# A change to a kernel

A Trainium2 kernel in Tile for eight cores. Each change is traced through the code before it is run; then its result is given, and at the end why.

## The inputs

From the reference program:

~~~python
kernel_name = 'mk_sandwich_d1_jaxref_r2_320b6b'
~~~

The reference program's inputs, by name, type and shape, before any split over the cores:

~~~text
L0_attn_x: bfloat16 [8, 1024, 512]
L0_attn_Wq: bfloat16 [512, 512]
L0_attn_bq: bfloat16 [512]
L0_attn_Wk: bfloat16 [512, 512]
L0_attn_bk: bfloat16 [512]
L0_attn_Wv: bfloat16 [512, 512]
L0_attn_bv: bfloat16 [512]
L0_attn_Wo: bfloat16 [512, 512]
L0_attn_bo: bfloat16 [512]
L0_ffn_weight: bfloat16 [512, 512]
~~~

## The kernel

This version passes the check below.

~~~python
import ml_dtypes
import numpy as np
import concourse.bass as bass
import concourse.tile as tile
from concourse import mybir
from concourse.libnrt import (
    PhysicalAddress,
    get_dma_mask_from_physical,
    logical_to_physical_core_id,
)
DT = mybir.dt
A = mybir.AluOpType
AF = mybir.ActivationFunctionType
AX = mybir.AxisListType
F32, BF, FP = DT.float32, DT.bfloat16, DT.float16
D, T, NT, NH = 512, 1024, 8, 16
EPS = 1e-5
QS = float(1.0 / np.sqrt(32.0))
MAGIC = 1536.0
def input_shard_spec():
    return {"L0_attn_x": (("core_a", "core_b", "hbm"), None, None)}
def _hadamard():
    h = np.array([[1.0]])
    while h.shape[0] < D:
        h = np.block([[h, h], [h, -h]])
    return h
def _bf_consts():
    ident = np.eye(128)
    had = _hadamard().reshape(4, 128, D).transpose(1, 0, 2).reshape(128, 4 * D)
    sel = np.zeros((128, 128))
    sel[0:2, :] = 1.0
    p, q = np.arange(128)[:, None], np.arange(64)[None, :]
    even = np.where(p < 64, (p <= q), True).astype(np.float64)
    first = np.where(p < 64, (p <= q), False).astype(np.float64)
    odd = np.where(p >= 64, (p - 64 <= q), True).astype(np.float64)
    m0 = np.concatenate([first, odd] + [even, odd] * 3, axis=1)
    m1 = np.concatenate([even, odd] * 4, axis=1)
    return np.concatenate([ident, sel, m0, m1, had], axis=1).astype(ml_dtypes.bfloat16)
def _f_consts():
    p = np.arange(128, dtype=np.float64)
    c = np.zeros((128, 8), np.float32)
    c[:, 0] = np.where(p < 64, p - 32, p - 160)
    c[:, 1] = p - 96
    c[:, 2] = EPS
    c[:, 3] = -MAGIC
    c[:, 4] = np.log(1e-5 * np.sqrt(512.0))
    c[:, 5] = MAGIC
    return c
def kernel(tc: tile.TileContext, ins: dict, outs: list) -> None:
    nc = tc.nc
    v, g_, a, pe, sp = nc.vector, nc.gpsimd, nc.scalar, nc.tensor, nc.sync
    out = outs[0]
    x = ins["L0_attn_x"][0].rearrange("(t p) d -> p t d", p=128)
    cb = nc.inline_tensor(_bf_consts(), name="cbf")
    cf = nc.inline_tensor(_f_consts(), name="cf32")
    with (
        tc.tile_pool(name="w", bufs=1) as w,
        tc.tile_pool(name="k", bufs=3) as k,
        tc.tile_pool(name="pss", bufs=2, space=bass.MemoryType.PSUM) as pss,
        tc.tile_pool(name="psm", bufs=4, space=bass.MemoryType.PSUM) as psm,
    ):
        def ps(shape, dt=F32, name="m"):
            return psm.tile(shape, dt, name=name, tag="m")
        recv = [w.tile([128, 7, D], BF, name=f"recv{t}") for t in range(NT)]
        res = [w.tile([128, D], BF, name=f"res{t}") for t in range(NT)]
        with tc.collective(
            replica_groups=[list(range(8))], shared_outs=[r[:] for r in recv], sems=NT
        ) as cc:
            a.preload_act_table_set("natural_log_exp_and_others")
            cbt = w.tile([128, 256 + 1024 + 4 * D], BF, name="cbt")
            cft = w.tile([128, 8], F32, name="cft")
            xs = [w.tile([128, 2, D], BF, name=f"x{i}") for i in range(4)]
            W = {n: k.tile([128, 4, D], BF, name="W" + n, tag="Wn", bufs=4) for n in "qkvof"}
            dram = {n: ins[f] for n, f in dict(q="L0_attn_Wq", k="L0_attn_Wk", v="L0_attn_Wv", o="L0_attn_Wo", f="L0_ffn_weight").items()}
            bcol = {n: w.tile([128, 4], BF, name="b" + n) for n in "qkv"}
            bo0 = w.tile([128, D], BF, name="bo0")
            def wload(n, eng):
                eng.dma_start(out=W[n][:], in_=dram[n].rearrange("(a p) i -> p a i", p=128))
            sp.dma_start(out=xs[0][:], in_=x[:, 0:2, :])
            a.dma_start(out=cbt[:, 0:256], in_=cb[:, 0:256])
            wload("q", sp)
            a.dma_start(out=cft[:], in_=cf[:, :])
            sp.dma_start(out=xs[1][:], in_=x[:, 2:4, :])
            wload("k", sp)
            wload("v", sp)
            sp.dma_start(out=xs[2][:], in_=x[:, 4:6, :])
            sp.dma_start(out=xs[3][:], in_=x[:, 6:8, :])
            for n in "qkv":
                sp.dma_start(out=bcol[n][:], in_=ins["L0_attn_b" + n].rearrange("(c p) -> p c", p=128))
            sp.dma_start(out=cbt[:, 256:], in_=cb[:, 256:])
            wload("o", sp)
            wload("f", sp)
            g_.memset(bo0[:], 0.0)
            sp.dma_start(out=bo0[0:1, :], in_=ins["L0_attn_bo"][None, :])
            identb = cbt[:, 0:128]
            sel = cbt[:, 128:256]
            msk = [cbt[:, 256:768], cbt[:, 768:1280]]
            had = cbt[:, 1280:].rearrange("p (c d) -> p c d", c=4)
            identh = w.tile([128, 128], FP, name="identh")
            v.tensor_copy(identh[:], identb)
            bE, bO, cEps, cNM, cLF, cM = (cft[:, i : i + 1] for i in range(6))
            WT = {n: w.tile([128, 4, D], BF if n in "qkvf" else FP, name="WT" + n) for n in "qkvof"}
            def wtrans(src, c2, name):
                p_ = ps([128, 2, D], BF, name="wtp")
                for j in range(2):
                    for o in range(4):
                        pe.transpose(p_[:, j, o * 128 : o * 128 + 128], src[:, o, (2 * c2 + j) * 128 : (2 * c2 + j) * 128 + 128], identb)
                return p_
            def wprep(n, engs):
                for c2 in range(2):
                    p_ = wtrans(W[n], c2, n)
                    if engs[c2] == "a":
                        a.copy(WT[n][:, 2 * c2 : 2 * c2 + 2, :], p_[:])
                    else:
                        v.tensor_copy(WT[n][:, 2 * c2 : 2 * c2 + 2, :], p_[:])
            def center(n, src):
                st = k.tile([128, 4, 6], F32, name="cst")
                mv = k.tile([128, 4, 2], F32, name="cmv")
                for c2 in range(2):
                    p_ = wtrans(src, c2, n)
                    for j in range(2):
                        c = 2 * c2 + j
                        v.bn_stats(st[:, c, :], p_[:, j, :])
                        v.bn_aggr(mv[:, c, :], st[:, c, :])
                        v.tensor_scalar(WT[n][:, c, :], p_[:, j, :], mv[:, c, 0:1], None, A.subtract)
            mv = w.tile([128, NT, 2], F32, name="mv1")
            lnv = w.tile([128, NT], F32, name="lnv")
            r1 = w.tile([128, NT], F32, name="r1")
            lnr1 = w.tile([128, NT], F32, name="lnr1")
            sgx = w.tile([128, NT], F32, name="sgx")
            e1 = w.tile([128, NT], F32, name="e1")
            xn = [w.tile([128, D], FP, name=f"xn{t}") for t in range(NT)]
            xT = [w.tile([128, 4, 512], FP, name=f"xT{h}") for h in range(2)]
            def ln1(i):
                sl = slice(2 * i, 2 * i + 2)
                for t in (2 * i, 2 * i + 1):
                    st = k.tile([128, 6], F32, name="st1")
                    v.bn_stats(st[:], xs[i][:, t % 2, :])
                    v.bn_aggr(mv[:, t, :], st[:])
                a.activation(lnv[:, sl], mv[:, sl, 1], AF.Ln, bias=cEps)
                a.activation(r1[:, sl], lnv[:, sl], AF.Exp, scale=-0.5)
                for t in (2 * i, 2 * i + 1):
                    v.tensor_scalar(xn[t][:], xs[i][:, t % 2, :], mv[:, t, 0:1], r1[:, t : t + 1], A.subtract, A.mult)
                    p_ = ps([128, 4, 128], FP, name="xtp")
                    for c in range(4):
                        pe.transpose(p_[:, c, :], xn[t][:, c * 128 : c * 128 + 128], identh[:])
                    dst = xT[t // 4][:, :, (t % 4) * 128 : (t % 4) * 128 + 128]
                    if t % 2:
                        v.tensor_copy(dst, p_[:])
                    else:
                        a.copy(dst, p_[:])
                a.activation(sgx[:, sl], lnv[:, sl], AF.Exp, scale=0.5)
                g_.tensor_scalar(lnr1[:, sl], lnv[:, sl], -0.5, None, A.mult)
                g_.tensor_tensor(e1[:, sl], r1[:, sl], r1[:, sl], A.mult)
                g_.tensor_scalar(e1[:, sl], e1[:, sl], EPS, None, A.mult)
            bqs = w.tile([128, 4], F32, name="bqs")
            bkf = w.tile([128, 4], F32, name="bkf")
            QT = [[w.tile([128, 512], FP, name=f"QT{g}{h}") for h in range(2)] for g in range(4)]
            KT = [[w.tile([128, 4, 128], FP, name=f"KT{g}{h}") for h in range(2)] for g in range(4)]
            KR = [[w.tile([128, 4, 128], FP, name=f"KR{g}{h}") for h in range(2)] for g in range(4)]
            V1 = [w.tile([128, NH, 33], FP, name=f"V1{t}") for t in range(NT)]
            V2 = [w.tile([128, NH, 33], FP, name=f"V2{t}") for t in range(NT)]
            def biases():
                v.tensor_scalar(bqs[:], bcol["q"][:], QS, None, A.mult)
                v.tensor_copy(bkf[:], bcol["k"][:])
                for t in range(NT):
                    g_.memset(V1[t][:, :, 32:33], 1.0)
                g_.memset(V2[0][64:128, :, :], 0.0)
                for g in range(4):
                    g_.memset(KR[g][0][:, 0, 64:128], 0.0)
            def qk(g, h):
                q_ = ps([128, 512])
                for c in range(4):
                    pe.matmul(q_[:], WT["q"][:, c, g * 128 : g * 128 + 128], xT[h][:, c, :], start=c == 0, stop=c == 3)
                a.activation(QT[g][h][:], q_[:], AF.Identity, bias=bqs[:, g : g + 1], scale=QS)
                k_ = ps([128, 4, 128])
                for c in range(4):
                    pe.matmul(k_[:].rearrange("p a b -> p (a b)"), WT["k"][:, c, g * 128 : g * 128 + 128], xT[h][:, c, :], start=c == 0, stop=c == 3)
                a.activation(KT[g][h][:], k_[:], AF.Identity, bias=bkf[:, g : g + 1])
                v.tensor_copy(KR[g][h][:, :, 0:64], KT[g][h][:, :, 0:64])
                v.tensor_copy(KR[g][h][:, 1:4, 64:128], KT[g][h][:, 0:3, 64:128])
                if h == 1:
                    v.tensor_copy(KR[g][1][:, 0, 64:128], KT[g][0][:, 3, 64:128])
            def vproj(t):
                p_ = ps([128, 512])
                for c in range(4):
                    pe.matmul(p_[:], xT[t // 4][:, c, (t % 4) * 128 : (t % 4) * 128 + 128], WT["v"][:, c, :], start=c == 0, stop=c == 3)
                v.tensor_copy(V1[t][:, :, 0:32], p_[:].rearrange("p (h d) -> p h d", h=NH))
                v.tensor_copy(V2[t][0:64, :, :], V1[t][0:64, :, :])
                if t + 1 < NT:
                    v.tensor_copy(V2[t + 1][64:128, :, :], V1[t][64:128, :, :])
            On = [w.tile([128, 4, D], FP, name=f"On{h}") for h in range(2)]
            def att(g, h, pr):
                s = pss.tile([128, 2, 4, 2, 64], F32, name="s")
                for i in range(2):
                    r = slice(32 * (2 * pr + i), 32 * (2 * pr + i) + 32)
                    for qb in range(8):
                        kk = KT if qb % 2 else KR
                        pe.matmul(s[:, i, qb // 2, qb % 2, :], kk[g][h][r, qb // 2, :], QT[g][h][r, qb * 64 : qb * 64 + 64], start=True, stop=True)
                P = k.tile([128, 2, 4, 2, 64], BF, name="P")
                a.activation(P[:, :, :, 0, :], s[:, :, :, 0, :], AF.Exp, bias=bE)
                a.activation(P[:, :, :, 1, :], s[:, :, :, 1, :], AF.Exp, bias=bO)
                Pf = P[:].rearrange("p i m e q -> p i (m e q)")
                eng = g_ if pr == 0 else v
                eng.tensor_tensor(Pf, Pf, msk[h].unsqueeze(1).broadcast_to([128, 2, 512]), A.mult)
                o = ps([128, 4, 2, 33])
                for qb in range(8):
                    for i in range(2):
                        hd = 4 * g + 2 * pr + i
                        m = 4 * h + qb // 2
                        vv = V1 if qb % 2 else V2
                        e = qb % 2
                        pe.matmul(o[64 * e : 64 * e + 64, qb // 2, i, :], P[:, i, qb // 2, e, :], vv[m][:, hd, :], start=True, stop=True)
                rd = k.tile([128, 4, 2], F32, name="rd")
                v.reciprocal(rd[:], o[:, :, :, 32])
                h0 = (4 * g + 2 * pr) * 32
                dst = On[h][:, :, h0 : h0 + 64].rearrange("p t (i d) -> p t i d", i=2)
                v.tensor_tensor(dst, o[:, :, :, 0:32], rd[:].unsqueeze(3).broadcast_to([128, 4, 2, 32]), A.mult)
            brow = w.tile([128, D], FP, name="brow")
            def bias_row():
                bvb = k.tile([128, 4, 128], BF, name="bvb", tag="u", bufs=2)
                v.tensor_copy(bvb[:], bcol["v"][:].unsqueeze(2).broadcast_to([128, 4, 128]))
                p_ = ps([128, D])
                for c in range(4):
                    pe.matmul(p_[:], bvb[:, c, :], WT["o"][:, c, :], start=c == 0, stop=False)
                pe.matmul(p_[:], sel, bo0[:], start=False, stop=True)
                st = k.tile([128, 6], F32, name="stb")
                m_ = k.tile([128, 2], F32, name="mvb")
                v.bn_stats(st[:], p_[:])
                v.bn_aggr(m_[:], st[:])
                full = w.tile([128, D], F32, name="bfull")
                hi = k.tile([128, D], FP, name="bhi", tag="u", bufs=2)
                v.tensor_scalar(full[:], p_[:], m_[:, 0:1], None, A.subtract)
                v.tensor_copy(hi[:], full[:])
                v.tensor_tensor(brow[:], full[:], hi[:], A.subtract)
                v.tensor_copy(brow[0:1, :], hi[0:1, :])
            def tern():
                sc = w.tile([128, 4], F32, name="sc")
                th = w.tile([128, 4], F32, name="th")
                nth = w.tile([128, 4], F32, name="nth")
                tt = k.tile([128, 4, D], BF, name="tt", tag="Wn", bufs=4)
                v.tensor_reduce(sc[:], W["f"][:], AX.X, A.add, apply_absolute_value=True)
                v.tensor_scalar(sc[:], sc[:], 1.0 / D, 1e-5, A.mult, A.max)
                v.tensor_scalar(th[:], sc[:], 0.5, None, A.mult)
                v.tensor_scalar(nth[:], sc[:], -0.5, None, A.mult)
                for o in range(4):
                    u = k.tile([128, D], BF, name="u", tag="u", bufs=2)
                    v.tensor_scalar(u[:], W["f"][:, o, :], nth[:, o : o + 1], sc[:, o : o + 1], A.is_lt, A.mult)
                    v.tensor_scalar(tt[:, o, :], W["f"][:, o, :], th[:, o : o + 1], sc[:, o : o + 1], A.is_gt, A.mult)
                    v.tensor_tensor(tt[:, o, :], tt[:, o, :], u[:], A.subtract)
                center("f", tt)
            def tail(t):
                h, tl = t // 4, t % 4
                p_ = ps([128, 4, 128], FP, name="otp")
                for c in range(4):
                    pe.transpose(p_[:, c, :], On[h][:, tl, c * 128 : c * 128 + 128], identh[:])
                OT = k.tile([128, 4, 128], FP, name="OT", tag="T3", bufs=4)
                a.copy(OT[:], p_[:])
                y = ps([128, D])
                pe.matmul(y[:], sel, brow[:], start=True, stop=False)
                for c in range(4):
                    pe.matmul(y[:], OT[:, c, :], WT["o"][:, c, :], start=False, stop=c == 3)
                junk = k.tile([128, D], BF, name="junk", tag="junk", bufs=2)
                s1 = k.tile([128, 8], F32, name="s1")
                a.activation(junk[:], y[:], AF.Square, accum_out=s1[:, 0:1])
                a.activation(s1[:, 1:2], s1[:, 0:1], AF.Ln, bias=cEps, scale=1.0 / D)
                a.activation(s1[:, 2:3], s1[:, 1:2], AF.Exp, bias=lnr1[:, t : t + 1], scale=-0.5)
                xm = k.tile([128, D], FP, name="xm")
                v.scalar_tensor_tensor(xm[:], y[:], s1[:, 2:3], xn[t][:], A.mult, A.add)
                p_ = ps([128, 4, 128], FP, name="xmp")
                for c in range(4):
                    pe.transpose(p_[:, c, :], xm[:, c * 128 : c * 128 + 128], identh[:])
                xmT = k.tile([128, 4, 128], FP, name="xmT", tag="T3", bufs=4)
                v.tensor_copy(xmT[:], p_[:])
                junk2 = k.tile([128, D], BF, name="junk2", tag="junk", bufs=2)
                a.activation(junk2[:], xm[:], AF.Square, accum_out=s1[:, 3:4])
                w_ = k.tile([128, 8], F32, name="w_")
                v.tensor_scalar(w_[:, 0:1], s1[:, 3:4], 1.0 / D, e1[:, t : t + 1], A.mult, A.add)
                a.activation(s1[:, 4:5], w_[:, 0:1], AF.Ln)
                a.activation(s1[:, 5:6], s1[:, 4:5], AF.Exp, bias=cLF, scale=0.5)
                xh = ps([128, D])
                for c in range(4):
                    pe.matmul(xh[:], xmT[:, c, :], had[:, c, :], start=c == 0, stop=c == 3)
                v.tensor_reduce(w_[:, 1:2], xh[:], AX.X, A.max, apply_absolute_value=True)
                v.tensor_scalar(w_[:, 2:3], w_[:, 1:2], s1[:, 5:6], 1.0 / 7.0, A.max, A.mult)
                v.reciprocal(w_[:, 3:4], w_[:, 2:3])
                qm = k.tile([128, D], FP, name="qm")
                v.tensor_scalar(qm[:], xh[:], w_[:, 3:4], MAGIC, A.mult, A.add)
                v.tensor_scalar(w_[:, 4:5], w_[:, 3:4], w_[:, 3:4], EPS * D, A.mult, A.mult)
                v.tensor_scalar(w_[:, 5:6], w_[:, 4:5], w_[:, 0:1], None, A.mult)
                x1 = k.tile([128, D], FP, name="x1")
                v.tensor_scalar(x1[:], xm[:], sgx[:, t : t + 1], mv[:, t, 0:1], A.mult, A.add)
                p_ = ps([128, 4, 128], FP, name="qp")
                for c in range(4):
                    pe.transpose(p_[:, c, :], qm[:, c * 128 : c * 128 + 128], identh[:])
                qT = k.tile([128, 4, 128], FP, name="qT", tag="T3", bufs=4)
                v.tensor_scalar(qT[:], p_[:], -MAGIC, 7.0, A.add, A.min)
                f = ps([128, D])
                for c in range(4):
                    pe.matmul(f[:], qT[:, c, :], WT["f"][:, c, :], start=c == 0, stop=c == 3)
                junk3 = k.tile([128, D], BF, name="junk3", tag="junk", bufs=2)
                a.activation(junk3[:], f[:], AF.Square, accum_out=s1[:, 6:7])
                s2 = k.tile([128, 2], F32, name="s2")
                a.activation(s2[:, 0:1], s1[:, 6:7], AF.Ln, bias=w_[:, 5:6], scale=1.0 / D)
                a.activation(s2[:, 1:2], s2[:, 0:1], AF.Exp, scale=-0.5)
                v.scalar_tensor_tensor(res[t][:], f[:], s2[:, 1:2], x1[:], A.mult, A.add)
            wprep("q", "av")
            ln1(0)
            ln1(1)
            wprep("k", "av")
            biases()
            for g in range(4):
                qk(g, 0)
            wprep("v", "av")
            for t in range(4):
                vproj(t)
            ln1(2)
            ln1(3)
            for g in range(4):
                for pr in range(2):
                    att(g, 0, pr)
            for g in range(4):
                qk(g, 1)
            for t in range(4, 8):
                vproj(t)
            center("o", W["o"])
            bias_row()
            for g in range(4):
                for pr in range(2):
                    att(g, 1, pr)
            tern()
            for t in range(NT):
                tail(t)
            def routes(arm):
                lg = arm.logical
                base = lg - lg % 8
                phys = [logical_to_physical_core_id(base + r, arm.node_id_4) for r in range(8)]
                return lg % 8, phys
            for arm in tc.SwitchCoreId([mybir.EngineType.Pool, mybir.EngineType.SP], n=256):
                rank, phys = routes(arm)
                if rank:
                    root = PhysicalAddress.from_phys(phys[0], node_id=arm.node_id_4)
                    mask = get_dma_mask_from_physical(phys[rank], phys[0])
                    for t in range(NT):
                        cc.remote_dma(
                            recv[t][:, rank - 1, :],
                            res[t][:],
                            remote_sem=cc.sems[t],
                            pid=root.pnc,
                            routing_id=root.rid,
                            dma_engine_mask=mask,
                        )
                else:
                    cc.wait_entry_barrier(synchronizes=[r[:] for r in recv])
                    inc = sum(get_dma_mask_from_physical(phys[r], phys[0]).bit_count() for r in range(1, 8))
                    for t in range(NT):
                        sp.dma_start(out=out[0, t * 128 : t * 128 + 128, :], in_=res[t][:])
                        cc.wait_inc(cc.sems[t], inc, acquire=[recv[t][:]])
                        sp.dma_start(
                            out=out[1:8, t * 128 : t * 128 + 128, :].rearrange("r p d -> p r d"),
                            in_=recv[t][:],
                        )
~~~

## The check

Each version is built for the chip and then run in the instruction-level simulator with its race detector on. The run must end, and the outputs must be finite and agree with the reference within bounds. A version can fail by a data race, a semaphore race, a deadlock, NaN or inf, wrong values, a read of memory that it has not written, or a refusal by the build. The simulator fills memory that was never written with NaN and refuses most reads of bytes that still belong to an earlier tile. Tile gives a tile its slot at its first write; tiles of one tag take their slots in the order in which the code first writes them, while other ready work may be reordered; a deadlock over slots is found when the kernel is built. The race detector takes semaphore waits and drains, with what follows from them, as order. Queue order serves between TensorE's matmuls and transposes, except in the row-tile case below; on another engine it does not order a compute instruction's write after an earlier compute instruction's read, whatever the distance. It also counts as data races, when nothing orders them, two engines on one PSUM bank and 32-partition quadrant, reads included; two matmuls from different row tiles of one tiling mode into one bank and quadrant; and two Pool instructions in which different Q7 cores both read or both write the same 16 partitions, the cores being counted from each operand's start partition. A wait on an engine's compute instruction covers its earlier compute instructions. Most reads of SBUF or PSUM bytes last written under another tensor's name are refused, padding included.

## Change 1, to the kernel above

~~~diff
--- before.py
+++ after.py
@@ -56,20 +56,19 @@
     with (
         tc.tile_pool(name="w", bufs=1) as w,
         tc.tile_pool(name="k", bufs=3) as k,
-        tc.tile_pool(name="pss", bufs=2, space=bass.MemoryType.PSUM) as pss,
-        tc.tile_pool(name="psm", bufs=4, space=bass.MemoryType.PSUM) as psm,
+        tc.tile_pool(name="pss", bufs=3, space=bass.MemoryType.PSUM) as pss,
+        tc.tile_pool(name="psm", bufs=5, space=bass.MemoryType.PSUM) as psm,
     ):
         def ps(shape, dt=F32, name="m"):
             return psm.tile(shape, dt, name=name, tag="m")
         recv = [w.tile([128, 7, D], BF, name=f"recv{t}") for t in range(NT)]
-        res = [w.tile([128, D], BF, name=f"res{t}") for t in range(NT)]
         with tc.collective(
             replica_groups=[list(range(8))], shared_outs=[r[:] for r in recv], sems=NT
         ) as cc:
             a.preload_act_table_set("natural_log_exp_and_others")
             cbt = w.tile([128, 256 + 1024 + 4 * D], BF, name="cbt")
             cft = w.tile([128, 8], F32, name="cft")
-            xs = [w.tile([128, 2, D], BF, name=f"x{i}") for i in range(4)]
+            xs = [w.tile([128, 2, D], BF, name=f"x{i}", tag="xr", bufs=4) for i in range(4)]
             W = {n: k.tile([128, 4, D], BF, name="W" + n, tag="Wn", bufs=4) for n in "qkvof"}
             dram = {n: ins[f] for n, f in dict(q="L0_attn_Wq", k="L0_attn_Wk", v="L0_attn_Wv", o="L0_attn_Wo", f="L0_ffn_weight").items()}
             bcol = {n: w.tile([128, 4], BF, name="b" + n) for n in "qkv"}
@@ -113,16 +112,21 @@
                         a.copy(WT[n][:, 2 * c2 : 2 * c2 + 2, :], p_[:])
                     else:
                         v.tensor_copy(WT[n][:, 2 * c2 : 2 * c2 + 2, :], p_[:])
+            negc = w.tile([128, D], BF, name="negc")
+            g_.memset(negc[:], -1.0 / D)
             def center(n, src):
-                st = k.tile([128, 4, 6], F32, name="cst")
-                mv = k.tile([128, 4, 2], F32, name="cmv")
-                for c2 in range(2):
-                    p_ = wtrans(src, c2, n)
-                    for j in range(2):
-                        c = 2 * c2 + j
-                        v.bn_stats(st[:, c, :], p_[:, j, :])
-                        v.bn_aggr(mv[:, c, :], st[:, c, :])
-                        v.tensor_scalar(WT[n][:, c, :], p_[:, j, :], mv[:, c, 0:1], None, A.subtract)
+                sm = k.tile([128, D], FP, name="sm", tag="sm", bufs=2)
+                g_.tensor_tensor(sm[:], src[:, 0, :], src[:, 1, :], A.add)
+                g_.tensor_tensor(sm[:], sm[:], src[:, 2, :], A.add)
+                g_.tensor_tensor(sm[:], sm[:], src[:, 3, :], A.add)
+                for c in range(4):
+                    p_ = ps([128, D])
+                    pe.matmul(p_[:], sm[:, c * 128 : c * 128 + 128], negc[:], start=True, stop=False)
+                    for o in range(4):
+                        pe.matmul(p_[:, o * 128 : o * 128 + 128], src[:, o, c * 128 : c * 128 + 128], identb, start=False, stop=True)
+                    a.copy(WT[n][:, c, :], p_[:])
+                    if c < 3:
+                        yield
             mv = w.tile([128, NT, 2], F32, name="mv1")
             lnv = w.tile([128, NT], F32, name="lnv")
             r1 = w.tile([128, NT], F32, name="r1")
@@ -145,10 +149,7 @@
                     for c in range(4):
                         pe.transpose(p_[:, c, :], xn[t][:, c * 128 : c * 128 + 128], identh[:])
                     dst = xT[t // 4][:, :, (t % 4) * 128 : (t % 4) * 128 + 128]
-                    if t % 2:
-                        v.tensor_copy(dst, p_[:])
-                    else:
-                        a.copy(dst, p_[:])
+                    v.tensor_copy(dst, p_[:])
                 a.activation(sgx[:, sl], lnv[:, sl], AF.Exp, scale=0.5)
                 g_.tensor_scalar(lnr1[:, sl], lnv[:, sl], -0.5, None, A.mult)
                 g_.tensor_tensor(e1[:, sl], r1[:, sl], r1[:, sl], A.mult)
@@ -185,24 +186,28 @@
                 p_ = ps([128, 512])
                 for c in range(4):
                     pe.matmul(p_[:], xT[t // 4][:, c, (t % 4) * 128 : (t % 4) * 128 + 128], WT["v"][:, c, :], start=c == 0, stop=c == 3)
-                v.tensor_copy(V1[t][:, :, 0:32], p_[:].rearrange("p (h d) -> p h d", h=NH))
+                a.copy(V1[t][:, :, 0:32], p_[:].rearrange("p (h d) -> p h d", h=NH))
                 v.tensor_copy(V2[t][0:64, :, :], V1[t][0:64, :, :])
                 if t + 1 < NT:
                     v.tensor_copy(V2[t + 1][64:128, :, :], V1[t][64:128, :, :])
             On = [w.tile([128, 4, D], FP, name=f"On{h}") for h in range(2)]
             def att(g, h, pr):
-                s = pss.tile([128, 2, 4, 2, 64], F32, name="s")
+                P = k.tile([128, 2, 4, 2, 64], BF, name="P")
+                ss = []
                 for i in range(2):
+                    s = pss.tile([128, 4, 2, 64], F32, name="s")
                     r = slice(32 * (2 * pr + i), 32 * (2 * pr + i) + 32)
                     for qb in range(8):
                         kk = KT if qb % 2 else KR
-                        pe.matmul(s[:, i, qb // 2, qb % 2, :], kk[g][h][r, qb // 2, :], QT[g][h][r, qb * 64 : qb * 64 + 64], start=True, stop=True)
-                P = k.tile([128, 2, 4, 2, 64], BF, name="P")
-                a.activation(P[:, :, :, 0, :], s[:, :, :, 0, :], AF.Exp, bias=bE)
-                a.activation(P[:, :, :, 1, :], s[:, :, :, 1, :], AF.Exp, bias=bO)
+                        pe.matmul(s[:, qb // 2, qb % 2, :], kk[g][h][r, qb // 2, :], QT[g][h][r, qb * 64 : qb * 64 + 64], start=True, stop=True)
+                    ss.append(s)
+                for i in range(2):
+                    a.activation(P[:, i, :, 0, :], ss[i][:, :, 0, :], AF.Exp, bias=bE)
+                    a.activation(P[:, i, :, 1, :], ss[i][:, :, 1, :], AF.Exp, bias=bO)
                 Pf = P[:].rearrange("p i m e q -> p i (m e q)")
                 eng = g_ if pr == 0 else v
                 eng.tensor_tensor(Pf, Pf, msk[h].unsqueeze(1).broadcast_to([128, 2, 512]), A.mult)
+                yield
                 o = ps([128, 4, 2, 33])
                 for qb in range(8):
                     for i in range(2):
@@ -245,17 +250,24 @@
                 v.tensor_scalar(nth[:], sc[:], -0.5, None, A.mult)
                 for o in range(4):
                     u = k.tile([128, D], BF, name="u", tag="u", bufs=2)
-                    v.tensor_scalar(u[:], W["f"][:, o, :], nth[:, o : o + 1], sc[:, o : o + 1], A.is_lt, A.mult)
-                    v.tensor_scalar(tt[:, o, :], W["f"][:, o, :], th[:, o : o + 1], sc[:, o : o + 1], A.is_gt, A.mult)
-                    v.tensor_tensor(tt[:, o, :], tt[:, o, :], u[:], A.subtract)
-                center("f", tt)
+                    g_.tensor_scalar(u[:], W["f"][:, o, :], nth[:, o : o + 1], sc[:, o : o + 1], A.is_lt, A.mult)
+                    g_.tensor_scalar(tt[:, o, :], W["f"][:, o, :], th[:, o : o + 1], sc[:, o : o + 1], A.is_gt, A.mult)
+                    g_.tensor_tensor(tt[:, o, :], tt[:, o, :], u[:], A.subtract)
+                yield
+                yield from center("f", tt)
+            resp = {}
+            def res(t):
+                if t // 2 not in resp:
+                    resp[t // 2] = w.tile([128, 2, D], BF, name=f"res{t // 2}", tag="xr", bufs=4)
+                return resp[t // 2][:, t % 2, :]
             def tail(t):
                 h, tl = t // 4, t % 4
                 p_ = ps([128, 4, 128], FP, name="otp")
                 for c in range(4):
                     pe.transpose(p_[:, c, :], On[h][:, tl, c * 128 : c * 128 + 128], identh[:])
-                OT = k.tile([128, 4, 128], FP, name="OT", tag="T3", bufs=4)
-                a.copy(OT[:], p_[:])
+                OT = k.tile([128, 4, 128], FP, name="OT", tag="T3", bufs=6)
+                v.tensor_copy(OT[:], p_[:])
+                yield
                 y = ps([128, D])
                 pe.matmul(y[:], sel, brow[:], start=True, stop=False)
                 for c in range(4):
@@ -267,10 +279,11 @@
                 a.activation(s1[:, 2:3], s1[:, 1:2], AF.Exp, bias=lnr1[:, t : t + 1], scale=-0.5)
                 xm = k.tile([128, D], FP, name="xm")
                 v.scalar_tensor_tensor(xm[:], y[:], s1[:, 2:3], xn[t][:], A.mult, A.add)
+                yield
                 p_ = ps([128, 4, 128], FP, name="xmp")
                 for c in range(4):
                     pe.transpose(p_[:, c, :], xm[:, c * 128 : c * 128 + 128], identh[:])
-                xmT = k.tile([128, 4, 128], FP, name="xmT", tag="T3", bufs=4)
+                xmT = k.tile([128, 4, 128], FP, name="xmT", tag="T3", bufs=6)
                 v.tensor_copy(xmT[:], p_[:])
                 junk2 = k.tile([128, D], BF, name="junk2", tag="junk", bufs=2)
                 a.activation(junk2[:], xm[:], AF.Square, accum_out=s1[:, 3:4])
@@ -278,6 +291,7 @@
                 v.tensor_scalar(w_[:, 0:1], s1[:, 3:4], 1.0 / D, e1[:, t : t + 1], A.mult, A.add)
                 a.activation(s1[:, 4:5], w_[:, 0:1], AF.Ln)
                 a.activation(s1[:, 5:6], s1[:, 4:5], AF.Exp, bias=cLF, scale=0.5)
+                yield
                 xh = ps([128, D])
                 for c in range(4):
                     pe.matmul(xh[:], xmT[:, c, :], had[:, c, :], start=c == 0, stop=c == 3)
@@ -288,13 +302,15 @@
                 v.tensor_scalar(qm[:], xh[:], w_[:, 3:4], MAGIC, A.mult, A.add)
                 v.tensor_scalar(w_[:, 4:5], w_[:, 3:4], w_[:, 3:4], EPS * D, A.mult, A.mult)
                 v.tensor_scalar(w_[:, 5:6], w_[:, 4:5], w_[:, 0:1], None, A.mult)
+                yield
                 x1 = k.tile([128, D], FP, name="x1")
-                v.tensor_scalar(x1[:], xm[:], sgx[:, t : t + 1], mv[:, t, 0:1], A.mult, A.add)
+                a.activation(x1[:], xm[:], AF.Identity, bias=mv[:, t, 0:1], scale=sgx[:, t : t + 1])
                 p_ = ps([128, 4, 128], FP, name="qp")
                 for c in range(4):
                     pe.transpose(p_[:, c, :], qm[:, c * 128 : c * 128 + 128], identh[:])
-                qT = k.tile([128, 4, 128], FP, name="qT", tag="T3", bufs=4)
+                qT = k.tile([128, 4, 128], FP, name="qT", tag="T3", bufs=6)
                 v.tensor_scalar(qT[:], p_[:], -MAGIC, 7.0, A.add, A.min)
+                yield
                 f = ps([128, D])
                 for c in range(4):
                     pe.matmul(f[:], qT[:, c, :], WT["f"][:, c, :], start=c == 0, stop=c == 3)
@@ -303,7 +319,14 @@
                 s2 = k.tile([128, 2], F32, name="s2")
                 a.activation(s2[:, 0:1], s1[:, 6:7], AF.Ln, bias=w_[:, 5:6], scale=1.0 / D)
                 a.activation(s2[:, 1:2], s2[:, 0:1], AF.Exp, scale=-0.5)
-                v.scalar_tensor_tensor(res[t][:], f[:], s2[:, 1:2], x1[:], A.mult, A.add)
+                v.scalar_tensor_tensor(res(t), f[:], s2[:, 1:2], x1[:], A.mult, A.add)
+            def run(gens):
+                for x_ in list(gens):
+                    if next(x_, "end") == "end":
+                        gens.remove(x_)
+            def drain(gens):
+                while gens:
+                    run(gens)
             wprep("q", "av")
             ln1(0)
             ln1(1)
@@ -316,21 +339,35 @@
                 vproj(t)
             ln1(2)
             ln1(3)
+            live = []
             for g in range(4):
                 for pr in range(2):
-                    att(g, 0, pr)
-            for g in range(4):
+                    live.append(att(g, 0, pr))
+                    run(live)
                 qk(g, 1)
+                if g == 1:
+                    live.append(center("o", W["o"]))
+                if g == 2:
+                    live.append(tern())
             for t in range(4, 8):
                 vproj(t)
-            center("o", W["o"])
+                run(live)
+            drain(live)
             bias_row()
-            for g in range(4):
-                for pr in range(2):
-                    att(g, 1, pr)
-            tern()
-            for t in range(NT):
-                tail(t)
+            units = [(g, pr) for g in range(4) for pr in range(2)]
+            started = 0
+            for step in range(40):
+                if step < 8:
+                    live.append(att(*units[step][:1], 1, units[step][1]))
+                if step % 2 == 0 and step < 8 and started < 4:
+                    live.append(tail(started))
+                    started += 1
+                if step >= 9 and started < 8:
+                    live.append(tail(started))
+                    started += 1
+                run(live)
+                if not live:
+                    break
             def routes(arm):
                 lg = arm.logical
                 base = lg - lg % 8
@@ -344,7 +381,7 @@
                     for t in range(NT):
                         cc.remote_dma(
                             recv[t][:, rank - 1, :],
-                            res[t][:],
+                            res(t),
                             remote_sem=cc.sems[t],
                             pid=root.pnc,
                             routing_id=root.rid,
@@ -354,7 +391,7 @@
                     cc.wait_entry_barrier(synchronizes=[r[:] for r in recv])
                     inc = sum(get_dma_mask_from_physical(phys[r], phys[0]).bit_count() for r in range(1, 8))
                     for t in range(NT):
-                        sp.dma_start(out=out[0, t * 128 : t * 128 + 128, :], in_=res[t][:])
+                        sp.dma_start(out=out[0, t * 128 : t * 128 + 128, :], in_=res(t))
                         cc.wait_inc(cc.sems[t], inc, acquire=[recv[t][:]])
                         sp.dma_start(
                             out=out[1:8, t * 128 : t * 128 + 128, :].rearrange("r p d -> p r d"),
~~~

### Trace

1. The hunks in order:
 - `pss` goes from 2 to 3 slots and `psm` from 4 to 5.
 - The eight `res` tiles go; the `x` tiles get tag `"xr"`, bufs 4.
 - `negc` is added, and `center` becomes a generator with a Pool sum `sm` and a PE mean subtraction.
 - The xT evacuation moves to VectorE, and `V1` evacuation to ScalarE.
 - `att` uses one `s` tile per head and yields once.
 - `tern` moves three ops to Pool and yields.
 - `res(t)` gives paired tiles under `"xr"`.
 - `tail` gets five yields, tag `T3` goes to 6, and `x1` moves to ScalarE.
 - `run`/`drain` and an interleaving step loop are added. The export reads `res(t)`.

2. PSUM. The new `s` is [128,4,2,64] fp32: 4·2·64·4 = 2048 bytes, one bank. Three `pss` banks plus five `psm` banks make 8, the whole PSUM. Could two row tiles meet in one bank? Heads i=0 and i=1 write separate `s` tiles, and a slot is reused only after the two `Exp` activations that read it. That closes it.

3. `xr`. The old `x` tile is [128,2,D] bf16 = 2048 bytes per partition, and a `res` pair has the same shape. The last reads of `xs[i]` are in `ln1(i)`, and all four `ln1` calls precede the step loop. The four pairs therefore take four slots that come free. Both halves of each pair are written (by tails 2j and 2j+1) before the export reads them. SBUF: −8 KiB for `res`, +1 for `negc`, +2 for `sm`, +2 for T3, a net fall.

4. `center`. `W[n]` holds row a·128+p, so `sm[k,i]` sums four rows. `sm.T @ negc` gives minus the mean over all 512 rows, since −1/512 is exact in bf16. This matmul has `start=True` over all 512 columns, so every bit of the bank is set. On the chip the four identity matmuls with `start=False` then add into their own 128 columns. The Trainium skill's PSUM page says that a set bit means accumulation, and that `last_mm` has no effect. The mean is right up to fp16 rounding of `sm`. Pool operands (`sm`, `src`, `u`, `tt`) all lie in SBUF, from partition 0, so the rule that GpSimd cannot touch PSUM is kept. The skill does not say whether Pool takes `is_lt` with pointer scalars.

5. First interleave. `center("o")` starts after g=1 and `tern()` after g=2, and `drain(live)` finishes both before `bias_row()`. `tt` is the sixth tile of tag `Wn` (4 slots), after q, k, v, o, f. f takes q's slot and tt takes k's; both were released by `wprep`. The order holds.

6. Step loop, by hand. Tails 0–3 are appended at steps 0, 2, 4, 6. Step 8 appends nothing. Steps 9, 10, 11, 12 append tails 4, 5, 6, 7. The last `att` starts at step 7 and ends at step 8, so `On[1]` is complete before tail 4. Five yields split a tail into S0…S5, one segment per step: tail 4 runs steps 9–14, tail 5 10–15, tail 6 11–16, tail 7 12–17. `run` goes oldest first.

7. Do tiles that now live across yields fit their slots? T3: OT lives S0–S1, xmT S2–S3, qT S4–S5. At most about five live together, within 6. `xm` (bufs 3 by default) lives S1–S4. xm4, xm5, xm6 are written at steps 10, 11, 12. xm7 is written at step 13, and in that step tail 4's S4 (`x1`, the last read of xm4) is traced earlier. Exactly three suffice. `w_` lives S2–S5: w_4 is written at step 11 and dies at step 14, where tail 4's S5 precedes tail 7's S2. It fits too.

8. `s1 = k.tile([128, 8], F32, name="s1")` has no `bufs`, so pool `k` gives it 3. Its first write is in S1: `a.activation(junk[:], y[:], AF.Square, accum_out=s1[:, 0:1])`. Its last use is in S5: `accum_out=s1[:, 6:7]`, then the `Ln` that reads `s1[:, 6:7]`. The life is S1–S5, one segment longer than `xm`.
 - Step 10: s1 of tail 4; s1 of tail 3 (written at step 7) still lives.
 - Step 11: tail 3's S5 runs first and frees its tile; s1 of tail 5.
 - Step 12: s1 of tail 6. Tails 4, 5, 6 hold all three slots.
 - Step 13: tail 7's S1 first-writes a fourth. Tail 4 is only at S4, and its S5 comes at step 14.

9. Can the scheduler escape by moving tail 4's S5 ahead of tail 7's S1? S5 writes `junk3` with tag `"junk"`, and tail 7's S1 writes `junk` with the same tag. Tiles of a tag are first written in code order, so tail 7's `junk` (step 13) must be written before tail 4's `junk3` (step 14). The instruction that first-writes tail 7's `junk` is the very one that first-writes its `s1`. It needs the slot of s1 of tail 4, 5 or 6. Each of these is released only after its own `junk3` activation, at step 14, 15 or 16, behind tail 7's `junk` in tag order. The cycle closes on every schedule.

10. Earlier tails. With spacing 2, s1 lives at steps 1–5, 3–7, 5–9, 7–11, never more than three at once. Only the last group breaks the count. The export adds no wait that matters here.

11. Weighing. The slot cycle between `s1` (3 slots, four needed at step 13) and the order of tag `junk` is certain and is found when the kernel is built, before any value is computed. The unsettled Pool comparison ops are only possible trouble. By the PSUM page the mean arithmetic looks sound, and the PSUM banks fit. The forecast is a deadlock over slots.

Verdict before the run: it deadlocks (chance of passing: 4 in 100).

### Result

The version deadlocked.

~~~text
concourse.bass_interp.DeadlockException: Deadlock detected!
Tile s1_1796 (needed by I-1797, InstActivation from kernel.py::277) is waiting for a slot of tag 's1' (without tag= or offset=, a tile's tag is its name) of pool 'k' (bufs=3); all of that tag's slots are held by s1_1653, s1_1697, s1_1742.
If the tiles on a line above must be live at the same time, raise bufs= for their tag or give some of them another tag.
Core 0, ins I-1798, InstActivation from kernel.py::278 deadlocked waiting for instruction I-1797, InstActivation from kernel.py::277 to complete in instruction I-1798
Core 0, ins I-1799, InstActivation from kernel.py::279 deadlocked waiting for instruction I-1798, InstActivation from kernel.py::278 to complete in instruction I-1799
Core 0, ins I-1801, InstTensorScalarPtr from kernel.py::281 deadlocked waiting for instruction I-1797, InstActivation from kernel.py::277 to complete in instruction I-1801
Core 0, ins I-1801, InstTensorScalarPtr from kernel.py::281 deadlocked waiting for instruction I-1799, InstActivation from kernel.py::279 to complete in instruction I-1801
Core 0, ins I-1808, InstActivation from kernel.py::318 deadlocked waiting for instruction I-1797, InstActivation from kernel.py::277 to start in instruction I-1808
Core 0, ins I-1810, InstActivation from kernel.py::320 deadlocked waiting for instruction I-1808, InstActivation from kernel.py::318 to complete in instruction I-1810
Core 0, ins I-1811, InstActivation from kernel.py::321 deadlocked waiting for instruction I-1810, InstActivation from kernel.py::320 to complete in instruction I-1811
Core 0, ins I-1813, InstTensorScalarPtr from kernel.py::322 deadlocked waiting for instruction I-1811, InstActivation from kernel.py::321 to complete in instruction I-1813
Core 0, ins I-1813, InstTensorScalarPtr from kernel.py::322 deadlocked waiting for instruction I-1808, InstActivation from kernel.py::318 to complete in instruction I-1813
Core 0, ins I-1836, InstMatmult from kernels/tile_own
~~~

## Why change 1 failed

Another version passed the same check. Against the failing version:

~~~diff
--- before.py
+++ after.py
@@ -123,7 +123,7 @@
                     p_ = ps([128, D])
                     pe.matmul(p_[:], sm[:, c * 128 : c * 128 + 128], negc[:], start=True, stop=False)
                     for o in range(4):
-                        pe.matmul(p_[:, o * 128 : o * 128 + 128], src[:, o, c * 128 : c * 128 + 128], identb, start=False, stop=True)
+                        pe.matmul(p_[:, o * 128 : o * 128 + 128], src[:, o, c * 128 : c * 128 + 128], identb, start=False, stop=o == 3)
                     a.copy(WT[n][:, c, :], p_[:])
                     if c < 3:
                         yield
@@ -273,11 +273,11 @@
                 for c in range(4):
                     pe.matmul(y[:], OT[:, c, :], WT["o"][:, c, :], start=False, stop=c == 3)
                 junk = k.tile([128, D], BF, name="junk", tag="junk", bufs=2)
-                s1 = k.tile([128, 8], F32, name="s1")
+                s1 = k.tile([128, 8], F32, name="s1", bufs=8)
                 a.activation(junk[:], y[:], AF.Square, accum_out=s1[:, 0:1])
                 a.activation(s1[:, 1:2], s1[:, 0:1], AF.Ln, bias=cEps, scale=1.0 / D)
                 a.activation(s1[:, 2:3], s1[:, 1:2], AF.Exp, bias=lnr1[:, t : t + 1], scale=-0.5)
-                xm = k.tile([128, D], FP, name="xm")
+                xm = k.tile([128, D], FP, name="xm", bufs=6)
                 v.scalar_tensor_tensor(xm[:], y[:], s1[:, 2:3], xn[t][:], A.mult, A.add)
                 yield
                 p_ = ps([128, 4, 128], FP, name="xmp")
@@ -287,7 +287,7 @@
                 v.tensor_copy(xmT[:], p_[:])
                 junk2 = k.tile([128, D], BF, name="junk2", tag="junk", bufs=2)
                 a.activation(junk2[:], xm[:], AF.Square, accum_out=s1[:, 3:4])
-                w_ = k.tile([128, 8], F32, name="w_")
+                w_ = k.tile([128, 8], F32, name="w_", bufs=8)
                 v.tensor_scalar(w_[:, 0:1], s1[:, 3:4], 1.0 / D, e1[:, t : t + 1], A.mult, A.add)
                 a.activation(s1[:, 4:5], w_[:, 0:1], AF.Ln)
                 a.activation(s1[:, 5:6], s1[:, 4:5], AF.Exp, bias=cLF, scale=0.5)
~~~

Four tails need `s1` at once, but `s1 = k.tile([128, 8], F32, name="s1")` takes three slots from pool `k`. The new yields cut each tail into six segments, S0 to S5. `s1` is first written in S1 and last read in S5. Tails 4 to 7 are appended at steps 9 to 12, and each advances one segment per step. At step 13 tails 4, 5 and 6 hold the slots (likely `s1_1653`, `s1_1697`, `s1_1742`), while tail 7's first activation, I-1797, needs a fourth.

Tail 4 would free its slot only after S5 at step 14. That segment's `junk3` activation, likely I-1808, shares tag `"junk"` with the `junk` that I-1797 writes. The checker's rule, that tiles of one tag are first written in code order, makes it wait: the message has I-1808 waiting for I-1797 to start. Each waits for the other. The rule comes from the check's text, and the shortage is in the message.

`bufs=8` on `s1` gives every tail its own slot and cures it. By recount `xm` needed only its three slots, so its `bufs=6` is not what removes this cycle; neither half of that hunk was run alone. In the kernel before the change `tail` had no yield: each tail's `junk3` preceded the next tail's `junk` in code order, so three slots were enough.

On a chip. The build stops while the instructions are being ordered, so no program exists and nothing reaches a chip.

The trace in hindsight. Step 8 decided it by counting `s1` over segments S1 to S5 and finding a fourth first write at step 13. Step 9 closed the cycle through tag `"junk"`. The message agrees: three holders, and I-1808 waiting for I-1797 to start.

Recounted, `xm` and `w_` do fit three slots as step 7 says, and step 10's intervals 1–5, 3–7, 5–9 and 7–11 hold. Step 7's "At most about five live together" is only a loose bound: the T3 peak in code order is three.



Step 4 left open whether Pool takes `is_lt` with pointer scalars. The passing version keeps those lines, so the build and simulator accept them.

To carry over. When a sequential body becomes a generator whose instances overlap, count for each tile tag the segments from first write to last use against its slots. Then check whether any instruction that must finish before a slot is released also first-writes a tile of another tag behind the blocked writer.
